# A change to a kernel

A Trainium2 kernel in raw Bass for eight cores. Each change is traced through the code before it is run; then its result is given, and at the end why.

## The inputs

From the reference program:

~~~python
kernel_name = 'mk_seq_postln_d1_jaxref_2048_932df3'
def setup_inputs(seed: int = 0):
    np.random.seed(seed)
    _w = jnp.asarray
    def _L0_attn_setup():
        import jax, jax.numpy as jnp
        import numpy as np
        B, S, D = (2, 2048, 2048)
        H, KVH, DH = (16, 4, 128)
        WIN = 128
        THETA = 10000.0
        def _rotate_half(t):
            half = t.shape[-1] // 2
            return jnp.concatenate([-t[..., half:], t[..., :half]], axis=-1)
        def _rope_tables(seq_len, head_dim, theta, dtype):
            inv_freq = 1.0 / theta ** (jnp.arange(0, head_dim, 2, dtype=jnp.float32) / head_dim)
            freqs = jnp.arange(seq_len, dtype=jnp.float32)[:, None] * inv_freq[None, :]
            cos = jnp.repeat(jnp.cos(freqs), 2, axis=-1).astype(dtype)
            sin = jnp.repeat(jnp.sin(freqs), 2, axis=-1).astype(dtype)
            return (cos[None, :, None, :], sin[None, :, None, :])
        key = jax.random.key(seed)
        ks = jax.random.split(key, 5)
        return {'x': jax.random.normal(ks[0], (B, S, D), dtype=jnp.float32), 'Wq': jax.random.normal(ks[1], (H * DH, D), dtype=jnp.float32) * 0.02, 'Wk': jax.random.normal(ks[2], (KVH * DH, D), dtype=jnp.float32) * 0.02, 'Wv': jax.random.normal(ks[3], (KVH * DH, D), dtype=jnp.float32) * 0.02, 'Wo': jax.random.normal(ks[4], (D, H * DH), dtype=jnp.float32) * 0.02}
    _L0_attn_in = _L0_attn_setup()
    def _L0_ffn_setup():
        import jax, jax.numpy as jnp
        import numpy as np
        _FP4_LUT = jnp.array([0.0, 0.5, 1.0, 1.5, 2.0, 3.0, 4.0, 6.0, -0.0, -0.5, -1.0, -1.5, -2.0, -3.0, -4.0, -6.0], dtype=jnp.float32)
        GROUP_SIZE = 128
        EPS = 1e-06
        def _dequant_fp4(packed_i32, scales_f16, group_size):
            out_f, in_p = packed_i32.shape
            w = packed_i32.astype(jnp.uint32)
            shifts = jnp.arange(8, dtype=jnp.uint32) * 4
            nib = w[:, :, None] >> shifts & jnp.uint32(15)
            vals = _FP4_LUT[nib.astype(jnp.int32)].reshape(out_f, in_p * 8)
            s = scales_f16.astype(jnp.float32).T
            s_full = jnp.repeat(s, group_size, axis=1)
            return vals * s_full
        key = jax.random.key(seed)
        k1, k2, k3, k4, k5 = jax.random.split(key, 5)
        B, S, H, I = (4, 2048, 2048, 5632)
        x = jax.random.normal(k1, (B, S, H), dtype=jnp.float32)
        gate_up_packed = jax.random.randint(k2, (2 * I, H // 8), 0, 2147483647, dtype=jnp.int32)
        gate_up_scales = jax.random.uniform(k3, (H // GROUP_SIZE, 2 * I), dtype=jnp.float32).astype(jnp.float16)
        down_packed = jax.random.randint(k4, (H, I // 8), 0, 2147483647, dtype=jnp.int32)
        down_scales = jax.random.uniform(k5, (I // GROUP_SIZE, H), dtype=jnp.float32).astype(jnp.float16)
        return {'x': x, 'gate_up_packed': gate_up_packed, 'gate_up_scales': gate_up_scales, 'down_packed': down_packed, 'down_scales': down_scales}
    _L0_ffn_in = _L0_ffn_setup()
    _d = {
        "L0_attn_x": _L0_attn_in["x"],
        "L0_attn_Wq": _L0_attn_in["Wq"],
        "L0_attn_Wk": _L0_attn_in["Wk"],
        "L0_attn_Wv": _L0_attn_in["Wv"],
        "L0_attn_Wo": _L0_attn_in["Wo"],
        "L0_ffn_gate_up_packed": _L0_ffn_in["gate_up_packed"],
        "L0_ffn_gate_up_scales": _L0_ffn_in["gate_up_scales"],
        "L0_ffn_down_packed": _L0_ffn_in["down_packed"],
        "L0_ffn_down_scales": _L0_ffn_in["down_scales"],
    }
    _x0 = _d["L0_attn_x"]
    _d["L0_attn_x"] = jax.random.normal(jax.random.fold_in(jax.random.key(seed), 1), (4, 4096, 2048), dtype=_x0.dtype)
    del _x0
    return _d
~~~

## The kernel

This version passes the check below. Parts that the changes do not touch are left out, as marked.

~~~python
import numpy as np
import ml_dtypes
import concourse.bass as bass
import concourse.mybir as mybir
from concourse.bass_utils import run_bass_kernel_spmd
F32 = mybir.dt.float32
BF16 = mybir.dt.bfloat16
F16 = mybir.dt.float16
U16 = mybir.dt.uint16
AF = mybir.ActivationFunctionType
ALU = mybir.AluOpType
AX = mybir.AxisListType
BF = ml_dtypes.bfloat16
S = 4096
D = 2048
NH, KVH, DH = 16, 4, 128
II = 5632
NT = 16
SCALE = float(DH ** -0.5)
UP14 = float(2.0 ** 14)
NEG = -1e30
ORD = [13, 15, 14, 12, 11, 10, 9, 8, 7, 6, 5, 4, 3, 2, 1, 0]
NBLK = [min(2 * i + 3, 32) for i in range(NT)]
pi_d = np.array([4 * (p % 512) + p // 512 for p in range(D)])
pi_j = np.array([4 * (p % 1408) + p // 1408 for p in range(II)])
JOBS = []
for _kind, _sp in [("KV", 0), ("KV", 1), ("Q", 0), ("Q", 1)] + [
        (_k, _s) for _s in range(2, 8) for _k in ("KV", "Q")]:
    if _kind == "Q":
        JOBS += [("Q", _sp, _x) for _x in range(8)]
    elif _sp == 0:
        JOBS += [("K", 0, _x) for _x in range(4)] + [("V", 0, _x) for _x in range(4)]
    else:
        for _x in range(4):
            JOBS += [("K", _sp, _x), ("V", _sp, _x)]
NJ = len(JOBS)
ROPE_RANK = []
# ... lines 38 to 41 left out
NROPE = _n
JOB_END = {}
for _n, _j in enumerate(JOBS):
    JOB_END[(_j[0], _j[1])] = _n + 1
ROPES_BY = {k: ROPE_RANK[e - 1] + 1 for k, e in JOB_END.items() if k[0] != "V"}
NU = 4 * NT
NROW = 4 * NU
U_BLK = [NBLK[ORD[u // 4]] for u in range(NU)]
U_CH = [(n + 7) // 8 for n in U_BLK]
U_PAIR = [(n + 1) // 2 for n in U_BLK]
CH0 = [0]
for _r in range(NROW):
    CH0.append(CH0[-1] + U_CH[_r // 4])
PAIR0 = [0]
for _u in range(NU):
    PAIR0.append(PAIR0[-1] + U_PAIR[_u])
NPAIR = PAIR0[-1]
PAIR_UNIT = [u for u in range(NU) for _ in range(U_PAIR[u])]
def on_dve(g):
    return g % 4 == 3
DVE_EV, ACT_EV = [0], [0]
for _g in range(NPAIR):
    DVE_EV.append(DVE_EV[-1] + on_dve(_g))
    ACT_EV.append(ACT_EV[-1] + (not on_dve(_g)))
def pieces(n):
    if n <= 17:
        return [(0, 128 * n)]
    return [(0, 2048), (2048, 128 * n)]
NWJ = 32
W_SLOT = [152 + p * 105 // (4 * NWJ) for p in range(4 * NWJ)]
PLAN = []
for _s in range(NROW + 9):
    q = [("Q", c) for c in range(U_CH[_s // 4])] if _s < NROW else []
    p = []
    if _s >= 5:
        u, quarter = divmod(_s - 5, 4)
        if u < NU:
            a = U_PAIR[u] * quarter // 4
            b = U_PAIR[u] * (quarter + 1) // 4
            p = [("T", PAIR0[u] + x) for x in range(a, b)]
    m = sorted([((i + 0.45) / len(q), e) for i, e in enumerate(q)]
               + [((i + 0.5) / len(p), e) for i, e in enumerate(p)]
               + [((i + 0.6) / W_SLOT.count(_s), ("W", W_SLOT.index(_s) + i))
                  for i in range(W_SLOT.count(_s))], key=lambda z: z[0])
    row = []
    for _, e in m:
        row.append(e)
        if e[0] == "T" and e[1] >= 2:
            row.append(("A", e[1] - 2))
    if _s == NROW + 8:
        row += [("A", NPAIR - 2), ("A", NPAIR - 1)]
    PLAN.append(row)
NSEQ = 264
LAST = 259
def build_program():
    nc = bass.Bass("TRN2", target_bir_lowering=False)
    def inp(name, shape, dt):
        return nc.dram_tensor(name, shape, dt, kind="ExternalInput").ap()
# ... lines 100 to 111 left out
    out_t = nc.dram_tensor("out_t", [NT, 128, D], F32, kind="ExternalOutput").ap()
    qd = nc.dram_tensor("qd", [8, 128, NH, 2, 128], BF16, kind="Internal").ap()
    rd = nc.dram_tensor("rd", [NU, 128, 4], F32, kind="Internal").ap()
    ond = nc.dram_tensor("ond", [NT, 128, NH, 128], BF16, kind="Internal").ap()
    r1d = nc.dram_tensor("r1d", [8, 128, D], F32, kind="Internal").ap()
    x2d = nc.dram_tensor("x2d", [NT, 128, D], F32, kind="Internal").ap()
    x2Td = nc.dram_tensor("x2Td", [8, 128, 16, 128], BF16, kind="Internal").ap()
    yd = nc.dram_tensor("yd", [8, 128, D], F32, kind="Internal").ap()
    def sb(name, kb, shape, dt):
        return nc.alloc_sbuf_tensor_at(name, shape, dt, offset=16512 + int(kb * 1024))
    Ks = [sb(f"K{s}", 4 * s, [128, 4, 512], BF16) for s in range(8)]
    Vs = [sb(f"V{s}", 32 + 4 * s, [128, 4, 512], BF16) for s in range(8)]
    wk = sb("wk", 64, [128, 16, 512], BF16)
    wv = sb("wv", 80, [128, 16, 512], BF16)
    wq = sb("wq", 96, [128, 16, 16, 128], BF16)
    xs = [sb(f"xs{b}", 160 + 16 * b, [128, 16, 512], BF16) for b in range(2)]
    tab = [sb(f"tab{b}", 192 + 4 * b, [128, 2, 512], F32) for b in range(2)]
    t1 = sb("t1", 200, [128, 512], F32)
    qtmp = [sb(f"qtmp{b}", 202 + b, [128, 512], BF16) for b in range(2)]
    Qst = [sb(f"Qst{b}", 204 + b, [128, 2, 2, 128], BF16) for b in range(2)]
    Sbig = [sb(f"Sbig{b}", 64 + 16 * b, [128, 4096], F32) for b in range(2)]
    Pbig = [sb(f"Pbig{b}", 96 + 8 * b, [128, 4096], BF16) for b in range(8)]
    Ssml = [sb(f"Ssml{b}", 64 + 8.5 * b, [128, 2176], F32) for b in range(2)]
    Psml = [sb(f"Psml{b}", 81 + 4.25 * b, [128, 2176], BF16) for b in range(8)]
    Qt = [sb(f"Qt{b}", 160 + 4 * b, [128, NH, 128], BF16) for b in range(2)]
    mask = [sb(f"mask{b}", 168 + 0.5 * b, [128, 2, 128], BF16) for b in range(2)]
    PTs = [sb(f"PTs{b}", 176 + 2 * b, [128, 512], F32) for b in range(4)]
    Ost = [sb(f"Ost{b}", 184 + 4 * b, [128, NH, 128], BF16) for b in range(2)]
    Rsb = [sb(f"Rsb{b}", 192 + 2 * b, [128, 128, 4], F32) for b in range(2)]
    WO_KB = [116 + 4 * x for x in range(11)] + [20, 24, 28] + [52, 56]
    wo = [sb(f"wo{h}", WO_KB[h], [128, D], BF16) for h in range(NH)]
    On = [sb(f"On{b}", kb, [128, NH, 128], BF16) for b, kb in enumerate((196, 200))]
    Oraw = [sb(f"Oraw{b}", 170 + 2 * b, [128, 512], F32) for b in range(2)]
    xw = [sb(f"xw{b}", 60 + 2 * b, [128, 512], F32) for b in range(2)]
    rL1 = sb("rL1", 96, [128, D], F32)
    stg = [sb(f"stg{b}", kb, [128, 512], F32) for b, kb in enumerate((174, 204))]
    xres = [sb(f"xres{b}", 8 * b, [128, D], F32) for b in range(2)]
    r1 = [sb(f"r1{b}", 160 + 8 * b, [128, D], F32) for b in range(2)]
# ... lines 150 to 156 left out
    X = [sb(f"X{b}", 40 + 2 * b, [128, 1024], U16) for b in range(4)]
# ... lines 158 to 163 left out
    x2f = [sb(f"x2f{b}", X2F_KB[b], [128, D], F32) for b in range(8)]
    yb = sb("yb", 204, [128, 8, 4, 6], F32)
    zb = sb("zb", 204.75, [128, 2, 4, 6], F32)
    junk = sb("junk", 205, [128, 512], BF16)
    ident = sb("ident", 206, [128, 128], BF16)
    pswap = sb("pswap", 206.25, [128, 128], BF16)
    identf = sb("identf", 169, [128, 128], F32)
    mm = sb("mm", 206.5, [128, 4, 4], F32)
    mneg = sb("mneg", 206.5625, [128, 4], F32)
    lp = sb("lp", 206.625, [128, 2, 4, 2], F32)
    lsum = sb("lsum", 206.6875, [128, 2, 4], F32)
    rr = sb("rr", 206.75, [128, 2, 4], F32)
    sb1 = sb("sb1", 206.8125, [128, 2, 4, 6], F32)
    mv = sb("mv", 207.0, [128, 2, 2], F32)
    ve = sb("ve", 207.0625, [128, 2], F32)
    vi = sb("vi", 207.09375, [128, 2], F32)
    rstd = sb("rstd", 207.125, [128, 2], F32)
    ymv = sb("ymv", 207.1875, [128, 8, 2], F32)
    ysq = sb("ysq", 207.25, [128, 8], F32)
# ... lines 183 to 194 left out
    sem = nc.alloc_semaphore
    dCon, dWv = sem("dCon"), sem("dWv")
    dX0 = [sem(f"dX0_{c}") for c in range(4)]
    dWk = [sem(f"dWk{c}") for c in range(4)]
    dWq = [sem(f"dWq{c}") for c in range(4)]
    dX = [sem("dXa"), sem("dXb")]
    dTab = [sem("dTabA"), sem("dTabB")]
    dQs = [sem("dQsA"), sem("dQsB")]
    tJ, tSw, aA, vC, vR = sem("tJ"), sem("tSw"), sem("aA"), sem("vC"), sem("vR")
    dQt = [sem("dQtA"), sem("dQtB")]
    dMk = [sem("dMkA"), sem("dMkB")]
    dIf = sem("dIf")
    dRw = [sem("dRwA"), sem("dRwB")]
    dRr = [sem("dRrA"), sem("dRrB")]
    dOs = [sem("dOsA"), sem("dOsB")]
    tQK, tT, tAV = sem("tQK"), sem("tT"), sem("tAV")
    vS, vM, vL, vRc, vEv = sem("vS"), sem("vM"), sem("vL"), sem("vRc"), sem("vEv")
    aE, aEv = sem("aE"), sem("aEv")
    dWo = [sem(f"dWo{h}") for h in range(NH)]
    dOr = [sem(f"dOr{b}") for b in range(2)]
    dXw = [sem("dXwA"), sem("dXwB")]
    dWs = [sem("dWsA"), sem("dWsB")]
# ... lines 217 to 240 left out
    vZ, vZb, vZm, vZe, vZi = sem("vZ"), sem("vZb"), sem("vZm"), sem("vZe"), sem("vZi")
    aYr, aZr, aZb, aN = sem("aYr"), sem("aZr"), sem("aZb"), sem("aN")
    def bf(ap):
        return ap.bitcast(BF16)
    def own_blocks(ap):
        return ap.rearrange("p (t o q) -> p t o q", t=2, o=2)[:, :, 1, :]
    def S_row(s):
        return (Sbig if s < 128 else Ssml)[s % 2]
    def P_row(s):
        return (Pbig if s < 128 else Psml)[s % 8]
    EPI = {140 + 9 * j: j for j in range(8)}
    def y_count(p, dg, tt):
        if p == 1 and dg == 3:
            return 28 + tt + 1
        return 4 * (4 * p + dg) + tt // 2 + 1
    with (
        nc.psum_tensor("ps", [128, 4096], F32) as ps,
        nc.Block() as blk,
    ):
        def bank(b):
            return ps[:, 512 * b:512 * b + 512]
        def sbuf2(k):
            return ps[:, 1024 * (k % 2):1024 * (k % 2) + 1024]
        def x2_row(x):
            return r1[1] if x % 2 else (r1[0], rL1)[x // 2 % 2]
        def xt_bank(x):
            y, m = divmod(x, 2)
            return 4 * (y % 2) + 2 * m if x < 14 else 4 + 2 * m
        def pt(g):
            return bank(4 + g % 2)
        def pair_rows(g):
            u = PAIR_UNIT[g]
            return 64 * min(2, U_BLK[u] - 2 * (g - PAIR0[u]))
        @blk.tensor
        def _(te):
            te.wait_ge(dCon, 32)
            def swap(j):
                q = ROPE_RANK[j]
                te.wait_ge(aA, j + 1)
                if q >= 2:
                    te.wait_ge(vR, q - 1)
                te.matmul(bank(4 + q % 2), pswap[:], qtmp[q % 2][:],
                          start=True, stop=True).then_inc(tSw, 1)
            for j, (kind, sp, x) in enumerate(JOBS):
                out = bank(j % 4)
                if kind == "K" and sp >= 1 and x == 0:
# ... lines 287 to 291 left out
                if j >= 4:
                    if JOBS[j - 4][0] == "V":
                        te.wait_ge(aA, j - 3)
                    else:
                        te.wait_ge(vR, ROPE_RANK[j - 4] + 1)
                if kind == "K":
                    for c in range(16):
# ... lines 299 to 308 left out
                else:
                    for hh in range(2):
                        for c in range(16):
                            ins = te.matmul(out[:, 256 * hh:256 * hh + 256],
                                            wq[:, 2 * x + hh, c, :],
                                            own_blocks(xs[sp % 2][:, c, :]),
                                            start=(c == 0), stop=(c == 15))
                ins.then_inc(tJ, 1)
                if j >= 1 and JOBS[j - 1][0] != "V":
                    swap(j - 1)
            swap(NJ - 1)
            te.wait_ge(aA, NJ)
            te.wait_ge(vR, NROPE)
            for s in range(NROW + 9):
                for kind, e in PLAN[s]:
                    if kind == "Q":
                        u, hh = divmod(s, 4)
                        k, g = divmod(u, 4)
                        n = CH0[s] + e
                        if hh == 0 and g == 0 and e == 0:
                            te.wait_ge(dQt[k % 2], 16 * (k // 2 + 1))
                            te.wait_ge(dMk[k % 2], 16 * (k // 2 + 1))
                        if n >= 2:
                            te.wait_ge(vS, n - 1)
                        b1 = min(8 * e + 8, U_BLK[u])
                        for b0 in range(8 * e, b1, 4):
                            w = 128 * (min(b0 + 4, b1) - b0)
                            c0 = 128 * (b0 - 8 * e)
                            masked = [0] if b0 == 0 else []
                            if b0 <= U_BLK[u] - 1 < b0 + 4 and ORD[k] != 15:
                                masked.append(U_BLK[u] - 1)
                            ins = te.matmul(
                                sbuf2(n)[:, c0:c0 + w], Qt[k % 2][:, 4 * g + hh, :],
                                Ks[b0 // 4][:, g, :w], start=True, stop=not masked)
                            for b in masked:
                                c1 = 128 * (b - 8 * e)
                                ins = te.matmul(
                                    sbuf2(n)[:, c1:c1 + 128], ident[:],
                                    mask[k % 2][:, int(b > 0), :],
                                    start=False, stop=(b == masked[-1]))
                        ins.then_inc(tQK, 1)
                    elif kind == "T":
                        u = PAIR_UNIT[e]
                        if e == PAIR0[u]:
                            te.wait_ge(aE, 4 * u + 4)
                        if e >= 2:
                            if on_dve(e - 2):
                                te.wait_ge(vEv, DVE_EV[e - 1])
                            else:
                                te.wait_ge(aEv, ACT_EV[e - 1])
                        j, n = e - PAIR0[u], pair_rows(e)
                        if e == 0:
                            te.wait_ge(dIf, 16)
                        for hh in range(4):
                            ins = te.transpose(
                                pt(e)[:n, 128 * hh:128 * hh + 128],
                                P_row(4 * u + hh).ap().bitcast(F32)[:, 128 * j:128 * j + n],
                                identf[:])
                        ins.then_inc(tT, 1)
                    elif kind == "W":
                        job, part = divmod(e, 4)
                        k, dg = divmod(job, 4)
                        if part == 0:
                            if dg == 0:
                                te.wait_ge(dOr[k % 2], 16 * (k // 2 + 1))
                            if job >= 1:
                                te.wait_ge(vWe, job)
                        for h in range(4 * part, 4 * part + 4):
                            if job == 0:
                                te.wait_ge(dWo[h], 16)
                            ins = te.matmul(bank(7), On[k % 2][:, h, :],
                                            wo[h][:, 512 * dg:512 * dg + 512],
                                            start=(h == 0), stop=(h == NH - 1))
                        if part == 3:
                            ins.then_inc(tW, 1)
                    else:
                        u = PAIR_UNIT[e]
                        if on_dve(e):
                            te.wait_ge(vEv, DVE_EV[e + 1])
                        else:
                            te.wait_ge(aEv, ACT_EV[e + 1])
                        if e == PAIR0[u] and u >= 1:
                            te.wait_ge(aO, u)
                        j, n = e - PAIR0[u], pair_rows(e)
                        g = u % 4
                        both = bf(PTs[e % 4][:n, :]).rearrange("p (q t) -> p q t", t=2)
                        for t in range(2):
                            ins = te.matmul(bank(6),
                                            Vs[j // 2][:n, 2 * (j % 2) + t,
                                                       128 * g:128 * g + 128],
                                            both[:, :, t], start=(j == 0 and t == 0),
                                            stop=(j == U_PAIR[u] - 1 and t == 1))
                        ins.then_inc(tAV, 1)
            def x2_transposes(x):
                y, m = divmod(x, 2)
                te.wait_ge(aXb, x + 1)
                for c in range(16):
                    dst = bf(bank(xt_bank(x) + c // 8))
                    ins = te.transpose(dst[:, 128 * (c % 8):128 * (c % 8) + 128],
                                       x2b[m][:, 128 * c:128 * c + 128], ident[:])
                    if c % 8 == 7:
                        ins.then_inc(tXT, 1)
            te.wait_ge(aO, NU)
            te.wait_ge(vWe, NWJ)
            for y in range(8):
                k = 8 + y
                te.wait_ge(dOr[k % 2], 16 * (k // 2 + 1))
                for half in range(2):
# ... lines 417 to 419 left out
                    for h in range(NH):
                        for dg in (2 * half, 2 * half + 1):
                            ins = te.matmul(bank(4 * (y % 2) + dg), On[k % 2][:, h, :],
                                            wo[h][:, 512 * dg:512 * dg + 512],
                                            start=(h == 0), stop=(h == NH - 1))
# ... lines 425 to 430 left out
            for t in range(LAST):
                p, v = divmod(t, 132)
                te.wait_ge(vDec, t + 1)
                wt = bf(dec[t % 5][:])
                if v < 88:
                    m, up = divmod(v, 2)
# ... lines 437 to 448 left out
                    if m >= 2:
                        te.wait_ge(vH if up else aSl, 2 * (gm - 1))
                    for n in range(4):
                        for b in range(4):
# ... lines 453 to 458 left out
                else:
                    dg, b = divmod(v - 88, 11)
                    for n in range(4):
                        for tt in range(8):
                            if b == 0 and n == 0:
                                if dg >= 1:
                                    q = 4 * (4 * p + dg - 1) + tt // 2 + 1
                                    te.wait_ge(vY if tt % 2 else aY, q)
                                elif tt == 0:
                                    te.wait_ge(vH, 88 * (p + 1))
                            ins = te.matmul(bank(tt),
                                            hT[:, 11 * n + b, 128 * tt:128 * tt + 128],
                                            wt[:, n, :], start=(b == 0 and n == 0),
                                            stop=(b == 10 and n == 3))
                ins.then_inc(tU, 1)
            for tt in range(8):
                for t in range(LAST, NSEQ):
# ... lines 476 to 478 left out
                    for n in range(4):
                        ins = te.matmul(bank(tt), hT[:, 11 * n + b, 128 * tt:128 * tt + 128],
                                        bf(dec[t % 5][:])[:, n, :], start=False,
                                        stop=(b == 10 and n == 3))
                ins.then_inc(tL, 1)
        @blk.scalar
        def _(sc):
            for j, (kind, sp, x) in enumerate(JOBS):
                q = ROPE_RANK[j]
                sc.wait_ge(tJ, j + 1)
                if kind == "V":
                    sc.activation(Vs[sp][:, x, :], bank(j % 4), AF.Copy).then_inc(aA, 1)
                else:
                    if q >= 2:
                        sc.wait_ge(tSw, q - 1)
                    sc.activation(qtmp[q % 2][:], bank(j % 4), AF.Copy).then_inc(aA, 1)
            def exp_piece(s, x):
                u, hh = divmod(s, 4)
                a, b = pieces(U_BLK[u])[x]
                last = x == len(pieces(U_BLK[u])) - 1
                if x == 0:
                    sc.wait_ge(vM, s + 1)
                    if s == 128:
                        sc.wait_ge(aE, 128)
                    if hh == 0 and u >= 2:
                        sc.wait_ge(tT, PAIR0[u - 1])
                        sc.wait_ge(vRc, u - 1)
                ins = sc.activation(P_row(s)[:, a:b], S_row(s)[:, a:b], AF.Exp,
                                    bias=mneg[:, s % 4:s % 4 + 1], scale=-1.0,
                                    accum_out=lp[:, u % 2, hh, x:x + 1])
                if last:
                    ins.then_inc(aE, 1)
            for s in range(NROW + 9):
                todo = list(range(len(pieces(U_BLK[(s - 1) // 4])))) if 1 <= s <= NROW else []
                if todo:
                    exp_piece(s - 1, todo.pop(0))
                seen = 0
                for kind, e in PLAN[s]:
                    if kind == "A" and e + 1 == PAIR0[PAIR_UNIT[e] + 1]:
                        u = PAIR_UNIT[e]
                        sc.wait_ge(tAV, PAIR0[u + 1])
                        if u >= 2:
                            sc.wait_ge(gO, u - 1)
                        sc.activation(Oraw[u % 2][:], bank(6), AF.Copy).then_inc(aO, 1)
                    if kind != "T" or on_dve(e):
                        continue
                    if seen == 1 and todo:
                        exp_piece(s - 1, todo.pop(0))
                    seen += 1
                    sc.wait_ge(tT, e + 1)
                    if e >= 4:
                        sc.wait_ge(tAV, e - 3)
                    n = pair_rows(e)
                    sc.activation(PTs[e % 4][:n, :], pt(e)[:n, :], AF.Copy).then_inc(aEv, 1)
                if todo:
                    exp_piece(s - 1, todo.pop(0))
            def x2_cast(x):
                sc.wait_ge(vX2, x + 1)
                if x >= 2:
                    sc.wait_ge(tXT, 2 * (x - 1))
                sc.activation(x2b[x % 2][:], x2_row(x)[:], AF.Copy).then_inc(aXb, 1)
            def x2T_evac(x):
                y, m = divmod(x, 2)
                if m and y >= 2:
                    sc.wait_ge(dX2s[y % 2], 16 * (y // 2))
                for half in range(2):
                    sc.wait_ge(tXT, 2 * x + half + 1)
                    if m == 0:
                        dst = x2T[:, 8 * half:8 * half + 8, 128 * y:128 * y + 128]
                    else:
                        dst = x2s[y % 2][:, 8 * half:8 * half + 8, :]
                    src = bf(bank(xt_bank(x) + half))
                    sc.activation(dst, src.rearrange("p (c q) -> p c q", q=128),
                                  AF.Copy).then_inc(aXT, 1)
            def x2_rstd(x):
                sc.wait_ge(vVi, x + 1)
                sc.activation(rstd[:, x % 2:x % 2 + 1], vi[:, x % 2:x % 2 + 1],
                              AF.Sqrt).then_inc(aRs, 1)
# ... lines 557 to 562 left out
            def y_squares(tt, dg):
                sc.wait_ge(vY if tt % 2 and dg < 3 else aY, y_count(1, dg, tt))
                q = 8 * dg + tt
                if q >= 1:
                    sc.wait_ge(aYq, q)
                sc.activation(junk[:], yres[tt][:, 512 * dg:512 * dg + 512], AF.Square,
                              accum_out=yq[:, tt, dg:dg + 1]).then_inc(aYq, 1)
            def y_rstd(j):
                if j is None:
                    sc.wait_ge(vYi, 1)
                    sc.activation(yr[:], yi[:], AF.Sqrt).then_inc(aYr, 1)
                else:
                    sc.wait_ge(vYi, j + 2)
                    sc.activation(yr[:, j:j + 1], yi[:, j:j + 1], AF.Sqrt).then_inc(aYr, 1)
            def normalise(p, j):
                gj = 8 * p + j
                dst = yep[j % 2] if p == 0 else yres[j]
                sc.wait_ge(vZi, gj + 1)
                sc.activation(zr[:, j % 2:j % 2 + 1], zi[:, j % 2:j % 2 + 1],
                              AF.Sqrt).then_inc(aZr, 1)
                sc.wait_ge(aZr, gj + 1)
                sc.activation(zbi[:, j % 2:j % 2 + 1], zn[:, j % 2:j % 2 + 1], AF.Copy,
                              scale=zr[:, j % 2:j % 2 + 1]).then_inc(aZb, 1)
                sc.wait_ge(aZb, gj + 1)
                sc.activation(dst[:], dst[:], AF.Identity, bias=zbi[:, j % 2:j % 2 + 1],
                              scale=zr[:, j % 2:j % 2 + 1]).then_inc(aN, 1)
            for t in range(NSEQ):
# ... lines 590 to 599 left out
                elif v >= 88 and (v - 88) % 11 == 10 and t < LAST:
                    dg = (v - 88) // 11
                    sc.wait_ge(tU, t + 1)
                    for tt in range(0, 8, 2):
# ... lines 604 to 608 left out
                        else:
                            dst = yres[tt][:, 512 * dg:512 * dg + 512]
                            if dg == 0 and tt == 0:
                                sc.wait_ge(dOut[0], 64)
                                sc.wait_ge(dOut[1], 64)
                        sc.activation(dst, bank(tt), AF.Copy, scale=UP14).then_inc(aY, 1)
                    if p == 1:
                        for tt in range(8):
# ... lines 617 to 631 left out
        def _(v):
            for j, (kind, sp, x) in enumerate(JOBS):
# ... lines 634 to 638 left out
                cos, sin = tab[sp % 2][:, 0, :], tab[sp % 2][:, 1, :]
                src, swp = bank(j % 4), bank(4 + q % 2)
                if kind == "Q":
                    cos = own_blocks(cos).unsqueeze(1).broadcast_to([128, 2, 2, 128])
                    sin = own_blocks(sin).unsqueeze(1).broadcast_to([128, 2, 2, 128])
                    src = src.rearrange("p (h t q) -> p h t q", h=2, t=2)
                    swp = swp.rearrange("p (h t q) -> p h t q", h=2, t=2)
                    tmp = t1[:].rearrange("p (h t q) -> p h t q", h=2, t=2)
                    n = 8 * sp + x
                    dst = Qst[n % 2][:]
                else:
                    tmp = t1[:]
                    dst = Ks[sp][:, x, :]
                v.wait_ge(tSw, q + 1)
                if q >= 1:
                    v.wait_ge(vR, q)
                v.tensor_tensor(tmp, swp, sin, ALU.mult)
                v.tensor_tensor(src, src, cos, ALU.mult).then_inc(vC, 1)
                v.wait_ge(vC, q + 1)
                if kind == "Q" and n >= 2:
                    v.wait_ge(dQs[n % 2], 16 * (n // 2))
                v.tensor_tensor(dst, src, tmp, ALU.add).then_inc(vR, 1)
            v.wait_ge(tJ, NJ)
            def l_recip(u):
                if u >= 2:
                    v.wait_ge(dRw[u % 2], 16 * (u // 2))
                v.wait_ge(vL, u + 1)
                v.reciprocal(rr[:, u % 2, :], lsum[:, u % 2, :]).then_inc(vRc, 1)
            for s in range(NROW + 9):
                u, hh = divmod(s, 4)
                need_l = s >= 5 and (s - 5) % 4 == 0 and (s - 5) // 4 < NU
                if need_l:
                    ul = (s - 5) // 4
                    np_ = len(pieces(U_BLK[ul]))
                    v.wait_ge(aE, 4 * ul + 4)
                    v.tensor_reduce(lsum[:, ul % 2, :], lp[:, ul % 2, :, :np_], AX.X,
                                    ALU.add).then_inc(vL, 1)
                for kind, e in PLAN[s]:
                    if kind == "Q":
                        n = CH0[s] + e
                        wid = 128 * (min(8 * e + 8, U_BLK[u]) - 8 * e)
                        if e == 0 and s >= 2:
                            v.wait_ge(aE, s - 1)
                        v.wait_ge(tQK, n + 1)
                        v.tensor_scalar(S_row(s)[:, 1024 * e:1024 * e + wid],
                                        sbuf2(n)[:, :wid], -SCALE, None, ALU.mult, ALU.min,
                                        accum_out=mm[:, s % 4, e:e + 1]).then_inc(vS, 1)
                    elif kind == "T" and on_dve(e):
                        v.wait_ge(tT, e + 1)
                        if e >= 4:
                            v.wait_ge(tAV, e - 3)
                        n = pair_rows(e)
                        v.tensor_copy(PTs[e % 4][:n, :], pt(e)[:n, :]).then_inc(vEv, 1)
                    elif kind == "W" and e % 4 == 3:
                        job = e // 4
                        v.wait_ge(tW, job + 1)
                        v.wait_ge(dXw[job % 2], 16 * (job // 2 + 1))
                        if job >= 2:
                            v.wait_ge(dWs[job % 2], 16 * (job // 2))
                        v.tensor_tensor(stg[job % 2][:], bank(7), xw[job % 2][:],
                                        ALU.add).then_inc(vWe, 1)
                    if need_l:
                        need_l = False
                        l_recip(ul)
                if need_l:
                    l_recip(ul)
                if s < NROW:
                    v.wait_ge(vS, CH0[s + 1])
                    v.tensor_reduce(mneg[:, s % 4:s % 4 + 1], mm[:, s % 4, :U_CH[u]], AX.X,
                                    ALU.min).then_inc(vM, 1)
            def x2_finish(x):
                v.wait_ge(vBn, x + 1)
                v.bn_aggr(mv[:, x % 2, :], sb1[:, x % 2, :, :]).then_inc(vMv, 1)
                v.wait_ge(vMv, x + 1)
                v.tensor_scalar(ve[:, x % 2:x % 2 + 1], mv[:, x % 2, 1:2], 1e-5, None,
                                ALU.add).then_inc(vVe, 1)
                v.wait_ge(vVe, x + 1)
                v.reciprocal(vi[:, x % 2:x % 2 + 1], ve[:, x % 2:x % 2 + 1]).then_inc(vVi, 1)
                v.wait_ge(aRs, x + 1)
                v.tensor_scalar(x2_row(x)[:], x2_row(x)[:], mv[:, x % 2, 0:1],
                                rstd[:, x % 2:x % 2 + 1], ALU.subtract,
                                ALU.mult).then_inc(vX2, 1)
# ... lines 721 to 745 left out
            def dequant(t):
# ... lines 747 to 749 left out
                if t == 0:
                    v.wait_ge(tAV, NPAIR)
                    v.wait_ge(dX2c, 64)
                words = X[t % 4][:, 0:512]
# ... lines 754 to 772 left out
            def y_stats(dg):
                for tt in range(8):
                    v.wait_ge(vY if tt % 2 else aY, y_count(0, dg, tt))
                    v.bn_stats(yb[:, tt, dg, :], yst[tt][:]).then_inc(vYb, 1)
# ... lines 777 to 789 left out
            def y_scale_last(j):
                v.wait_ge(aYq, 25 + j)
                v.tensor_reduce(ya[:, j:j + 1], yq[:, j, :], AX.X, ALU.add).then_inc(vYa, 1)
                v.wait_ge(vYa, j + 1)
                v.tensor_scalar(ye[:, j:j + 1], ya[:, j:j + 1], 1.0 / D, 1e-6, ALU.mult,
                                ALU.add).then_inc(vYe, 1)
                v.wait_ge(vYe, j + 2)
                v.reciprocal(yi[:, j:j + 1], ye[:, j:j + 1]).then_inc(vYi, 1)
# ... lines 798 to 810 left out
            def z_stats(p, j):
                gj = 8 * p + j
                z = yep[j % 2] if p == 0 else yres[j]
                v.wait_ge(vZ, gj + 1)
                for dg in range(4):
                    ins = v.bn_stats(zb[:, j % 2, dg, :], z[:, 512 * dg:512 * dg + 512])
                ins.then_inc(vZb, 1)
# ... lines 818 to 887 left out
        def _(gp):
            for c in range(4):
                gp.dma_start(out=xs[0][:, 4 * c:4 * c + 4, :], in_=x_in[0, c]
                             ).then_inc(dX0[c], 16)
                gp.dma_start(out=wk[:, 4 * c:4 * c + 4, :], in_=wk_in[c]
                             ).then_inc(dWk[c], 16)
            gp.dma_start(out=wv[:], in_=wv_in[:, :, :]).then_inc(dWv, 16)
            gp.dma_start(out=xs[1][:].rearrange("p (a c) q -> p a c q", a=4),
                         in_=x_in[1].rearrange("a p c q -> p a c q")).then_inc(dX[1], 16)
            for c in range(4):
                gp.dma_start(out=wq[:, 4 * c:4 * c + 4, :, :], in_=wq_in[c]
                             ).then_inc(dWq[c], 16)
            for sp in range(2, 8):
                gp.wait_ge(tJ, JOB_END[("Q", sp - 2)])
                gp.dma_start(out=xs[sp % 2][:].rearrange("p (a c) q -> p a c q", a=4),
                             in_=x_in[sp].rearrange("a p c q -> p a c q")
                             ).then_inc(dX[sp % 2], 16)
            for u in range(NU):
                k, g = divmod(u, 4)
                if u == 32:
                    gp.wait_ge(tQK, CH0[128])
                    gp.wait_ge(tT, PAIR0[32])
                    gp.wait_ge(tAV, PAIR0[32])
                    for h in range(NH):
                        gp.dma_start(out=wo[h][:], in_=wo_in[h]).then_inc(dWo[h], 16)
                gp.wait_ge(aO, u + 1)
                gp.wait_ge(dRr[u % 2], 16 * (u // 2 + 1))
                if g == 0 and k >= 2:
                    gp.wait_ge(dOs[k % 2], 16 * (k // 2))
                gp.tensor_tensor(Ost[k % 2][:, 4 * g:4 * g + 4, :],
                                 Oraw[u % 2][:].rearrange("p (h q) -> p h q", h=4),
                                 Rsb[u % 2][:].rearrange("p q h -> p h q"),
                                 ALU.mult).then_inc(gO, 1)
        @blk.sync
        def _(sy):
# ... lines 923 to 926 left out
            def load_q(k):
                i = ORD[k]
                for b in range(2):
                    sy.wait_ge(dQs[b], 16 * (4 * (i // 2 + 1)))
                if k >= 2:
                    sy.wait_ge(tQK, CH0[16 * (k - 1)])
                sy.dma_start(out=Qt[k % 2][:], in_=qd[i // 2][:, :, i % 2, :]
                             ).then_inc(dQt[k % 2], 16)
                sy.dma_start(out=mask[k % 2][:], in_=masks_in[i]).then_inc(dMk[k % 2], 16)
            for j, (kind, sp, x) in enumerate(JOBS):
                if kind == "Q":
                    n = 8 * sp + x
                    sy.wait_ge(vR, ROPE_RANK[j] + 1)
                    sy.dma_start(out=qd[sp][:, 2 * x:2 * x + 2, :, :], in_=Qst[n % 2][:]
                                 ).then_inc(dQs[n % 2], 16)
# ... lines 942 to 944 left out
                if kind == "Q" and sp == 7 and x == 0:
                    sy.wait_ge(tJ, JOB_END[("Q", 6)])
                    load_q(0)
                    sy.dma_start(out=identf[:], in_=identf_in[:, :]).then_inc(dIf, 16)
            load_q(1)
            def load_on(k):
                sy.wait_ge(dOs[k % 2], 16 * (k // 2 + 1))
                if 2 <= k < 10:
                    sy.wait_ge(tW, 4 * (k - 1))
                elif k >= 10:
                    sy.wait_ge(tWo, 2 * (k - 9))
                sy.dma_start(out=On[k % 2][:], in_=ond[k]).then_inc(dOr[k % 2], 16)
            def load_xw(job):
                k, dg = divmod(job, 4)
                if job >= 2:
                    sy.wait_ge(vWe, job - 1)
                sy.dma_start(out=xw[job % 2][:],
                             in_=xres_in[ORD[k]][:, 512 * dg:512 * dg + 512]
                             ).then_inc(dXw[job % 2], 16)
            stored = 0
            for s in range(NROW + 9):
                u = (s - 5) // 4
                if s >= 5 and (s - 5) % 4 == 0 and u < NU:
                    k, g = divmod(u, 4)
                    sy.wait_ge(vRc, u + 1)
                    sy.dma_start(out=rd[u], in_=rr[:, u % 2, :]).then_inc(dRw[u % 2], 16)
                    sy.wait_ge(dRw[u % 2], 16 * (u // 2 + 1))
                    if u >= 2:
                        sy.wait_ge(gO, u - 1)
                    else:
                        sy.wait_ge(vR, NROPE)
                    sy.dma_start(out=Rsb[u % 2][:],
                                 in_=rd[u].unsqueeze(0).broadcast_to([128, 128, 4])
# ... lines 978 to 980 left out
                    if g == 1 and k >= 1:
                        sy.wait_ge(gO, 4 * k)
                        sy.dma_start(out=ond[k - 1], in_=Ost[(k - 1) % 2][:]
                                     ).then_inc(dOs[(k - 1) % 2], 16)
                    if u == 34:
                        sy.wait_ge(tAV, PAIR0[32])
                        for b in range(2):
                            load_on(b)
                            load_xw(b)
                while stored < NWJ and W_SLOT[4 * stored + 3] < s:
                    sy.wait_ge(vWe, stored + 1)
                    sy.dma_start(out=r1d[stored // 4][:, 512 * (stored % 4):
                                                      512 * (stored % 4) + 512],
                                 in_=stg[stored % 2][:]).then_inc(dWs[stored % 2], 16)
                    if stored + 2 < NWJ:
                        load_xw(stored + 2)
                    if stored % 4 == 3 and stored // 4 + 2 < 8:
                        load_on(stored // 4 + 2)
                    stored += 1
            def load_xres(y):
                if y >= 2:
                    sy.wait_ge(vW, 4 * (y - 1))
                sy.dma_start(out=xres[y % 2][:], in_=xres_in[ORD[8 + y]]
                             ).then_inc(dXr[y % 2], 16)
            def load_r1(y):
                if y >= 2:
                    sy.wait_ge(dX2c if y % 2 else dX2[0], 16 * (y // 2))
                    sy.wait_ge(aXb, 2 * y - 3)
                sy.dma_start(out=x2_row(2 * y)[:], in_=r1d[y]).then_inc(dRl[y % 2], 16)
            def load_unit(t):
                if t >= 4:
                    sy.wait_ge(vDec, t - 3)
                sy.dma_start(out=X[t % 4][:], in_=units_in[t % 132]).then_inc(dU[t % 4], 16)
            load_on(8)
            load_on(9)
            sy.wait_ge(tQK, CH0[NROW])
            load_xres(0)
            load_xres(1)
# ... lines 1019 to 1044 left out
            def load_ep(j):
                if j >= 1:
                    sy.wait_ge(vZ, j)
                else:
                    for tt in range(8):
                        sy.wait_ge(dY[tt], 64)
                if j >= 2:
                    sy.wait_ge(dOut[j % 2], 16 * (j // 2))
                sy.dma_start(out=yep[j % 2][:], in_=yd[j]).then_inc(dYe[j % 2], 16)
                sy.dma_start(out=x2e[:], in_=x2d[j]).then_inc(dXe, 16)
# ... lines 1055 to 1096 left out
def _rope_tables():
    inv_freq = 1.0 / (10000.0 ** (np.arange(0, DH, 2, dtype=np.float32) / DH))
    freqs = np.arange(S, dtype=np.float32)[:, None] * inv_freq[None, :]
    cos = np.repeat(np.cos(freqs), 2, axis=-1).astype(np.float32).T.copy()
    sin = np.repeat(np.sin(freqs), 2, axis=-1).astype(np.float32).T.copy()
    sin_eff = sin.copy()
    sin_eff[:64] *= -1.0
    return cos, sin_eff
def _positions(par):
    return list(range(32)) if par else [31] + list(range(31))
def _masks(par):
    out = np.zeros((NT, 128, 2, 128), np.float32)
    tri = np.where(np.arange(128)[None, :] <= np.arange(128)[:, None], 0.0, NEG)
    pos = _positions(par)
    for i in range(NT):
        t = 2 * i + par
        for p in range(NBLK[i]):
            if pos[p] <= t:
                continue
            assert p in (0, NBLK[i] - 1)
            out[i, :, int(p > 0), :] = tri if pos[p] == t + 1 else NEG
    return out.astype(BF)
# ... lines 1119 to 1188 left out
~~~

## The check

Each version is built for the chip and then run in the instruction-level simulator with its race detector on. The run must end, and the outputs must be finite and agree with the reference within bounds. A version can fail by a data race, a semaphore race, a deadlock, NaN or inf, wrong values, a read of memory that it has not written, or a refusal by the build. The simulator fills memory that was never written with NaN and refuses most reads of bytes that still belong to an earlier tile.

## Change 1, to the kernel above

~~~diff
--- before.py
+++ after.py
@@ -63,9 +63,13 @@
 for _g in range(NPAIR):
     DVE_EV.append(DVE_EV[-1] + on_dve(_g))
     ACT_EV.append(ACT_EV[-1] + (not on_dve(_g)))
-def pieces(n):
+def by_dma(u, hh):
+    return u < 32 and hh == 0
+def pieces(n, dma=False):
     if n <= 17:
         return [(0, 128 * n)]
+    if dma and n % 2:
+        return [(0, 2048), (2048, 128 * n - 128), (128 * n - 128, 128 * n)]
     return [(0, 2048), (2048, 128 * n)]
 NWJ = 32
 W_SLOT = [152 + p * 105 // (4 * NWJ) for p in range(4 * NWJ)]
@@ -130,7 +134,9 @@
     qtmp = [sb(f"qtmp{b}", 202 + b, [128, 512], BF16) for b in range(2)]
     Qst = [sb(f"Qst{b}", 204 + b, [128, 2, 2, 128], BF16) for b in range(2)]
     Sbig = [sb(f"Sbig{b}", 64 + 16 * b, [128, 4096], F32) for b in range(2)]
-    Pbig = [sb(f"Pbig{b}", 96 + 8 * b, [128, 4096], BF16) for b in range(8)]
+    Pbig = [sb(f"Pbig{b}", 96 + 8 * b, [128, 4096], BF16) for b in range(6)]
+    Pd = sb("Pd", 144, [128, 4096], BF16)
+    Td = [sb(f"Td{b}", kb, [128, 32, 128], BF16) for b, kb in enumerate((152, 196))]
     Ssml = [sb(f"Ssml{b}", 64 + 8.5 * b, [128, 2176], F32) for b in range(2)]
     Psml = [sb(f"Psml{b}", 81 + 4.25 * b, [128, 2176], BF16) for b in range(8)]
     Qt = [sb(f"Qt{b}", 160 + 4 * b, [128, NH, 128], BF16) for b in range(2)]
@@ -170,7 +176,7 @@
     identf = sb("identf", 169, [128, 128], F32)
     mm = sb("mm", 206.5, [128, 4, 4], F32)
     mneg = sb("mneg", 206.5625, [128, 4], F32)
-    lp = sb("lp", 206.625, [128, 2, 4, 2], F32)
+    lp = sb("lp", 207.75, [128, 2, 4, 3], F32)
     lsum = sb("lsum", 206.6875, [128, 2, 4], F32)
     rr = sb("rr", 206.75, [128, 2, 4], F32)
     sb1 = sb("sb1", 206.8125, [128, 2, 4, 6], F32)
@@ -204,6 +210,8 @@
     dQt = [sem("dQtA"), sem("dQtB")]
     dMk = [sem("dMkA"), sem("dMkB")]
     dIf = sem("dIf")
+    dPT = sem("dPT")
+    gLp = sem("gLp")
     dRw = [sem("dRwA"), sem("dRwB")]
     dRr = [sem("dRrA"), sem("dRrB")]
     dOs = [sem("dOsA"), sem("dOsB")]
@@ -247,7 +255,10 @@
     def S_row(s):
         return (Sbig if s < 128 else Ssml)[s % 2]
     def P_row(s):
-        return (Pbig if s < 128 else Psml)[s % 8]
+        if s >= 128:
+            return Psml[s % 8]
+        u, hh = divmod(s, 4)
+        return Pbig[(3 * u + hh - 1) % 6] if hh else Pd
     EPI = {140 + 9 * j: j for j in range(8)}
     def y_count(p, dg, tt):
         if p == 1 and dg == 3:
@@ -359,9 +370,11 @@
                         j, n = e - PAIR0[u], pair_rows(e)
                         if e == 0:
                             te.wait_ge(dIf, 16)
-                        for hh in range(4):
+                        h0 = 1 if u < 32 else 0
+                        for hh in range(h0, 4):
+                            c0 = 128 * (hh - h0)
                             ins = te.transpose(
-                                pt(e)[:n, 128 * hh:128 * hh + 128],
+                                pt(e)[:n, c0:c0 + 128],
                                 P_row(4 * u + hh).ap().bitcast(F32)[:, 128 * j:128 * j + n],
                                 identf[:])
                         ins.then_inc(tT, 1)
@@ -391,13 +404,20 @@
                             te.wait_ge(aO, u)
                         j, n = e - PAIR0[u], pair_rows(e)
                         g = u % 4
-                        both = bf(PTs[e % 4][:n, :]).rearrange("p (q t) -> p q t", t=2)
+                        w = 384 if u < 32 else 512
+                        both = bf(PTs[e % 4][:n, :w]).rearrange("p (q t) -> p q t", t=2)
+                        if u < 32 and j == 0:
+                            te.wait_ge(dPT, 16 * (u + 1))
                         for t in range(2):
-                            ins = te.matmul(bank(6),
-                                            Vs[j // 2][:n, 2 * (j % 2) + t,
-                                                       128 * g:128 * g + 128],
-                                            both[:, :, t], start=(j == 0 and t == 0),
-                                            stop=(j == U_PAIR[u] - 1 and t == 1))
+                            val = Vs[j // 2][:n, 2 * (j % 2) + t, 128 * g:128 * g + 128]
+                            first = j == 0 and t == 0
+                            last = j == U_PAIR[u] - 1 and t == 1
+                            ins = te.matmul(bank(6)[:, 512 - w:512], val, both[:, :, t],
+                                            start=first, stop=last)
+                            if u < 32:
+                                ins = te.matmul(bank(6)[:, 0:128], val,
+                                                Td[u % 2][:n, 2 * j + t, :],
+                                                start=first, stop=last)
                         ins.then_inc(tAV, 1)
             def x2_transposes(x):
                 y, m = divmod(x, 2)
@@ -494,22 +514,38 @@
                     sc.activation(qtmp[q % 2][:], bank(j % 4), AF.Copy).then_inc(aA, 1)
             def exp_piece(s, x):
                 u, hh = divmod(s, 4)
-                a, b = pieces(U_BLK[u])[x]
-                last = x == len(pieces(U_BLK[u])) - 1
+                mine = by_dma(u, hh)
+                a, b = pieces(U_BLK[u], mine)[x]
+                last = x == len(pieces(U_BLK[u], mine)) - 1
                 if x == 0:
                     sc.wait_ge(vM, s + 1)
                     if s == 128:
                         sc.wait_ge(aE, 128)
+                    if s == 0:
+                        sc.wait_ge(gLp, 1)
+                    if mine and u >= 1:
+                        sc.wait_ge(dPT, 16 * u)
                     if hh == 0 and u >= 2:
+                        sc.wait_ge(vRc, u - 1)
+                    if hh == (1 if u < 32 else 0) and u >= 2:
                         sc.wait_ge(tT, PAIR0[u - 1])
-                        sc.wait_ge(vRc, u - 1)
-                ins = sc.activation(P_row(s)[:, a:b], S_row(s)[:, a:b], AF.Exp,
+                if mine:
+                    m = min(b - a, 256)
+                    src = S_row(s)[:, a:b].rearrange("p (g j t) -> p g t j", t=2, j=m // 2)
+                    dst = Pd[:, a:a + max(b - a, 256)].rearrange(
+                        "p (g t j) -> p g t j", t=2, j=128)[:, :, :, :m // 2]
+                else:
+                    src, dst = S_row(s)[:, a:b], P_row(s)[:, a:b]
+                ins = sc.activation(dst, src, AF.Exp,
                                     bias=mneg[:, s % 4:s % 4 + 1], scale=-1.0,
                                     accum_out=lp[:, u % 2, hh, x:x + 1])
                 if last:
                     ins.then_inc(aE, 1)
             for s in range(NROW + 9):
-                todo = list(range(len(pieces(U_BLK[(s - 1) // 4])))) if 1 <= s <= NROW else []
+                todo = []
+                if 1 <= s <= NROW:
+                    up, hp = divmod(s - 1, 4)
+                    todo = list(range(len(pieces(U_BLK[up], by_dma(up, hp)))))
                 if todo:
                     exp_piece(s - 1, todo.pop(0))
                 seen = 0
@@ -529,8 +565,9 @@
                     if e >= 4:
                         sc.wait_ge(tAV, e - 3)
                     n = pair_rows(e)
-                    sc.activation(PTs[e % 4][:n, :], pt(e)[:n, :], AF.Copy).then_inc(aEv, 1)
-                if todo:
+                    w = 384 if PAIR_UNIT[e] < 32 else 512
+                    sc.activation(PTs[e % 4][:n, :w], pt(e)[:n, :w], AF.Copy).then_inc(aEv, 1)
+                while todo:
                     exp_piece(s - 1, todo.pop(0))
             def x2_cast(x):
                 sc.wait_ge(vX2, x + 1)
@@ -669,7 +706,7 @@
                 need_l = s >= 5 and (s - 5) % 4 == 0 and (s - 5) // 4 < NU
                 if need_l:
                     ul = (s - 5) // 4
-                    np_ = len(pieces(U_BLK[ul]))
+                    np_ = len(pieces(U_BLK[ul], ul < 32))
                     v.wait_ge(aE, 4 * ul + 4)
                     v.tensor_reduce(lsum[:, ul % 2, :], lp[:, ul % 2, :, :np_], AX.X,
                                     ALU.add).then_inc(vL, 1)
@@ -688,7 +725,8 @@
                         if e >= 4:
                             v.wait_ge(tAV, e - 3)
                         n = pair_rows(e)
-                        v.tensor_copy(PTs[e % 4][:n, :], pt(e)[:n, :]).then_inc(vEv, 1)
+                        w = 384 if PAIR_UNIT[e] < 32 else 512
+                        v.tensor_copy(PTs[e % 4][:n, :w], pt(e)[:n, :w]).then_inc(vEv, 1)
                     elif kind == "W" and e % 4 == 3:
                         job = e // 4
                         v.wait_ge(tW, job + 1)
@@ -902,6 +940,7 @@
                 gp.dma_start(out=xs[sp % 2][:].rearrange("p (a c) q -> p a c q", a=4),
                              in_=x_in[sp].rearrange("a p c q -> p a c q")
                              ).then_inc(dX[sp % 2], 16)
+            gp.memset(lp[:], 0.0).then_inc(gLp, 1)
             for u in range(NU):
                 k, g = divmod(u, 4)
                 if u == 32:
@@ -987,6 +1026,15 @@
                         for b in range(2):
                             load_on(b)
                             load_xw(b)
+                if s % 4 == 2 and s < 128:
+                    u = s // 4
+                    sy.wait_ge(aE, 4 * u + 1)
+                    if u >= 2:
+                        sy.wait_ge(tAV, PAIR0[u - 1])
+                    elif u == 1:
+                        sy.wait_ge(vR, NROPE)
+                    sy.dma_start_transpose(out=Td[u % 2][:, :2 * U_PAIR[u], :],
+                                           in_=Pd[:, :256 * U_PAIR[u]]).then_inc(dPT, 16)
                 while stored < NWJ and W_SLOT[4 * stored + 3] < s:
                     sy.wait_ge(vWe, stored + 1)
                     sy.dma_start(out=r1d[stored // 4][:, 512 * (stored % 4):
~~~

### Trace

1. The diff, in order.
 - `by_dma`, `pieces(n, dma)`: row hh=0 of units u<32 may split into three exp pieces.
 - `Pbig` 8 to 6 slots (96..144 KB). `Pd` 144..152. `Td` 152..160 and 196..204.
 - `lp` moved to 207.75 with three columns. New `dPT`, `gLp`. New `P_row`.
 - PE "T": three transposes for u<32, c0 from 0, 384 fp32 columns.
 - PE "A": two matmuls per t into bank 6 (columns 128:512 and 0:128), plus a wait on dPT.
 - ACT `exp_piece`: waits moved, permuted write into Pd, evacuation width w. The tail `if todo` becomes `while todo`.
 - DVE: np_ and w. GpSimd: memset of lp. SP: a DMA transpose Pd to Td at s%4==2.

2. `pieces`. ORD[0..7] is 13,15,14,12,11,10,9,8, so the block counts for u<32 are 29,32,31,27,25,23,21,19, all above 17. Unit 32 has 17 and one piece. For n=29 the DMA row has (0,2048), (2048,3584), (3584,3712). The middle length is 1536, a multiple of 256. For n=19 the middle is 256. Row lists come from `by_dma(up, hp)` both in the loop and in exp_piece, so they agree; `while todo` drains three.

3. lp. Does DVE read an unwritten column 2? For odd n, np_=3 and rows hh=1..3 write only columns 0 and 1. `gp.memset(lp[:], 0.0)` gives zero, and ACT waits `gLp` at s=0 before aE reaches DVE, so the order is carried. For n=32, np_=2. Reuse of lp[u%2] is still guarded by `vRc, u - 1` at hh==0. Space: 16512 + 207.75*1024 = 229248, plus 96 bytes = 229344, under 224 KiB = 229376. Small tensors in the left-out lines 183 to 194 may lie near; that cannot be read here.

4. Pbig. The index is (3u+hh-1)%6: even units take 0..2, odd ones 3..5. The wait `tT, PAIR0[u - 1]` at hh==1 covers unit u-2. Psml reaches 81+34=115 KB; unit 31 holds 120..144, and unit 30 (96..120) is transposed by tT>=PAIR0[31], awaited at u=32, hh=0. No overlap is left open.

5. Td and Pd against other tenants. Td[1] at 196..204 shares bytes with tab1, t1 and qtmp: u=1 waits `vR, NROPE`, and each vR follows tSw, so those readers are done. On0/On1 use 196..204 from u==34, after `tAV, PAIR0[32]`. wo at 116..160 is loaded after the same count, and the AV of unit 31 itself waits dPT 512. Td[0] and Pd overlay wq; aE>=1 lies behind vM, vS and tQK, after every projection matmul on PE. Td reuse: `tAV, PAIR0[u - 1]` covers unit u-2. These close.

6. dPT. Can two transposes be in flight on one semaphore? Transpose u waits aE>=4u+1, that is row 4u, which waited dPT>=16u. One at a time; no mixing of increments. A single issuing queue transposes, so the two-stream corruption that the Trainium skill describes does not arise.

7. Deadlock? For u=2, SP at s=10 waits aE>=9 and tAV>=PAIR0[1]. PE finishes unit 0's AV around s=9, after T pairs of unit 1, which need aE>=8. ACT row 8 waits dPT 32, from SP s=6, which needs aE>=5. The block at s=9 before it waits vRc 2 and no gO. For u=31 (s=126) the preceding block waits gO>=29, met by AVs of unit 28, which PE reaches by s=121. AV of unit u waits dPT at about s=4u+5, later than all that the transpose needs. No cycle.

8. Layout. V is indexed by partition p and t as key 256j+2p+t. The exp writes dst[g,t,jj] from src[g,jj,t], so Pd column 256g+128t+jj holds key 256g+2jj+t. Transposing 128-column blocks gives Td[p,2j+t,q], matching `Td[u % 2][:n, 2 * j + t, :]`. For the odd tail, m=128, and columns a..a+63 and a+128..a+191 are written; n=64 rows are read. Consistent.

9. The transpose reads `Pd[:, :256 * U_PAIR[u]]`, unit 0: 3840 columns. Columns 3648..3711 and 3776..3839 were not written through Pd. Are they NaN? The bytes lie in wq, filled by the wq DMA (the whole 96..160 KB), so they are finite, and the resulting Td rows 64..127 of the last chunk are not consumed. A check of tile ownership on these raw overlays might object; that stays a smaller risk. Operand rules: 2-byte data, 128 partitions, SBUF destination, SP queue, offsets a multiple of 32 (16512=516*32). Legal as the Trainium skill states it.

10. Bank 6 accumulation. The lines are
 `first = j == 0 and t == 0`
 `te.matmul(bank(6)[:, 512 - w:512], val, both[:, :, t], start=first, stop=last)`
 `te.matmul(bank(6)[:, 0:128], val, Td..., start=first, stop=last)`.
 Both groups sit in one 2 KiB bank and all four quadrants, and stay open together over all pairs. Unit 0, j=0, t=0: the first matmul starts, clears the bank's bits, and writes columns 128:512 with bits set. The second also has start=True. The Trainium skill's PSUM page says a first_mm matmul clears the written bits of the whole bank in the quadrants it writes, whichever columns it covers. So the bits of 128:512 become clear while the data stays. At t=1 the matmul into 128:512 has start=False, finds clear bits, and overwrites. The t=0 product of pair 0 is lost for heads hh=1..3. At j=1 and after, the bits are set and adding is right. Columns 0:128 are correct.

11. Does any line make the loss harmless? For ordinary units the lost part is 128 even keys of the first 256, with nonzero weights, while lsum still counts them. On a parity-0 core, position 0 is block 31 and mostly masked, so the lost keys there are half of that block, 64 rows of the pair, and 64 of block 0; block 0 still counts. The Q projections run two groups in one bank, but one after the other, so that pattern is not the same. The loss happens in every unit u<32, on every schedule.

12. Size. The affected tokens have about 2048 to 4096 keys, so up to 128 missing is a few percent of weight, roughly a fifth of the attention vector's random magnitude. The attention branch after Wo is small against the residual, so the final error may be near half a percent. The bound is not printed; a loose one could let it through. A checker of open accumulation groups would object as well.

13. Weighing. Order, space and layout close. The certain fault is the second start in bank 6 clearing the first group's bits. It should appear as finite wrong values. The remaining doubt is tolerance, with the partly stale Pd read as a lesser risk.

Verdict before the run: it gives wrong values (chance of passing: 22 in 100).

### Result

The version read memory that it had not written, or went out of bounds.

~~~text
RuntimeError: Attempt to read data for sbuf tensor Pd_79 (id: 42) accessed memory that's potentially conflicting with
  - wq_61 (line 125, 
~~~

## Trying a fix

Step 9 names it: unit 0's transpose reads `Pd` columns 3648..3711 and 3776..3839, still `wq`'s bytes. The cut message names Pd_79, wq_61 and, for wq, line 125. `Pd` must own them first. Step 10's second start in bank 6 needs mending too.

~~~diff
--- before.py
+++ after.py
@@ -418,5 +418,5 @@
                                 ins = te.matmul(bank(6)[:, 0:128], val,
                                                 Td[u % 2][:n, 2 * j + t, :],
-                                                start=first, stop=last)
+                                                start=False, stop=last)
                         ins.then_inc(tAV, 1)
             def x2_transposes(x):
@@ -523,5 +523,5 @@
                         sc.wait_ge(aE, 128)
                     if s == 0:
-                        sc.wait_ge(gLp, 1)
+                        sc.wait_ge(gLp, 2)
                     if mine and u >= 1:
                         sc.wait_ge(dPT, 16 * u)
@@ -942,4 +942,6 @@
                              ).then_inc(dX[sp % 2], 16)
             gp.memset(lp[:], 0.0).then_inc(gLp, 1)
+            gp.wait_ge(tJ, NJ)
+            gp.memset(Pd[:, 128 * U_BLK[0] - 128:256 * U_PAIR[0]], 0.0).then_inc(gLp, 1)
             for u in range(NU):
                 k, g = divmod(u, 4)
~~~

The memset follows every read of `wq` by `tJ` and precedes row 0's exp by `gLp` 2, so all 3840 columns belong to `Pd`; units 4 to 7 then write all 4096. In bank 6 only the first matmul clears the bits, and the second overwrites columns 0:128 where they are clear. No wait closes a cycle. The block order of the DMA transpose, and `lp` at 207.75 beside tensors in left-out lines, remain the risks. Chance of passing: 73 in 100.

The patched version stopped with an error in the simulator.

~~~text
RuntimeError: I-3993: start=False matmul into ps outside an open accumulation group in that PSUM bank (none started, already stopped, or the data belongs to another group): missing start=True?
~~~

### A second try, on top of the first

The read of `Pd` is gone: PE waits `dPT` before unit 0's first matmul into bank 6, so the transpose has run. The first try's other edit fell short and brought this message. Its matmul into `bank(6)[:, 0:128]` has start=False, but the only start in the bank was into columns 128:512, so for the simulator no open group holds columns 0:128. A start there while the other group is open would clear the other's bits, as step 10 found. The repair can give each column range its own start without two open groups. Running the `Td` group after the first group's stop, in the unit's last pair, does so, in the order the Q projections already use in one bank, and needs no new buffer.

~~~diff
--- before.py
+++ after.py
@@ -415,8 +415,15 @@
                             ins = te.matmul(bank(6)[:, 512 - w:512], val, both[:, :, t],
                                             start=first, stop=last)
-                            if u < 32:
-                                ins = te.matmul(bank(6)[:, 0:128], val,
-                                                Td[u % 2][:n, 2 * j + t, :],
-                                                start=False, stop=last)
+                        if u < 32 and j == U_PAIR[u] - 1:
+                            for jj in range(U_PAIR[u]):
+                                m = pair_rows(PAIR0[u] + jj)
+                                for t in range(2):
+                                    ins = te.matmul(
+                                        bank(6)[:, 0:128],
+                                        Vs[jj // 2][:m, 2 * (jj % 2) + t,
+                                                    128 * g:128 * g + 128],
+                                        Td[u % 2][:m, 2 * jj + t, :],
+                                        start=(jj == 0 and t == 0),
+                                        stop=(jj == U_PAIR[u] - 1 and t == 1))
                         ins.then_inc(tAV, 1)
             def x2_transposes(x):
~~~

The second start clears bits only after the first group has stopped, and its sums stay as data. `tAV` for the last pair now follows the last `Td` matmul, so the waits before the evacuation and before `Td` is rewritten still cover every read. Each chunk keeps its 128 or 64 rows, and no wait is added. What remains is the DMA transpose's layout, which no value has yet confirmed, the left-out neighbours of `lp`, and later overlays. Chance of passing: 77 in 100.

The patched version passed the check.

The run confirms the patched version in the simulator; it was not run on a chip. The patch cures both faults, and neither hunk was tested alone. The `Td` matmuls no longer interleave with the other heads' pairs. The second try's "for the simulator no open group holds columns 0:128" is not shown: the message also offers "already stopped", and in the last pair `stop=last` closes the group just before the start=False matmul. Nor must each column range have its own start on a chip. The unit's single start clears the bits of the whole bank, so the first try's matmul into columns 0:128 would overwrite there and add from then on (not run). Moving the `Td` group to the last pair therefore serves the simulator's rule about open groups; a chip only needed the second start taken out of the open group.

## Why change 1 failed

The rule that decides is the check's own: most reads of bytes that still belong to an earlier tile are refused, whatever they hold, and this DMA transpose's read is one of them. Before the change, PE read only P columns that exp had written.

The second fault falls under another rule: a start clears the written bits of the whole bank. In this kernel the simulator also requires an open accumulation group for a start=False matmul, and that requirement stopped the first try. One group at a time in bank 6 protected it before.

The code suggests a chip would not be harmed by the stale read (not run): the values are finite weights, and they reach only Td rows 64..127 of the last chunks, which `Td[u % 2][:n, 2 * j + t, :]` skips with n = 64. By this reading the check needs the memset and the results do not depend on it.

The trace in hindsight. Step 9 found the exact columns and rightly saw that the bytes "are finite", but it went wrong in leaving tile ownership as "a smaller risk". It tested for NaN and for consumption, although the check states outright that most such reads are refused. Step 5 had already placed Pd over wq, but settled only ordering.

Step 13 ranked wrongly. Unit 0's transpose is certain too, and it comes first: the AV matmuls wait on `dPT`, which that transpose increments.

Steps 10 and 11 hold by the whole-bank clearing rule. No run shows the lost product itself, since neither try kept the second start inside the open group. The patched version starts columns 0:128 only after the other group's stop. Step 12's size estimate was never tested.

To carry over. When a new bulk read covers a rounded-up width of a buffer laid over an earlier tensor, list the columns its producers write in the first short-tailed unit. A gap that no earlier write through the new buffer has covered still belongs to the earlier tensor, and this checker refuses most such reads, this DMA transpose's included, even if the old bytes are finite and the result is discarded.
